# A change to a kernel

A Trainium2 kernel in raw Bass. Each change is traced through the code before it is run; then its result is given, and at the end why.

## The inputs

From the reference program:

~~~python
kernel_name = 'mk_gnn_resnorm_d1_gnn_r32_1c1727'
_drawn_inputs = setup_inputs
def setup_inputs(seed: int=0):
    np.random.seed(seed)
    _w = jnp.asarray
    def _rec_inputs():
        import jax
        import jax.numpy as jnp
        _gk = jax.random.key(seed)
        x = -0.001812 + 1 * jax.random.normal(jax.random.fold_in(_gk, 1), (3125, 32), jnp.float32)
        _s = jax.random.randint(jax.random.fold_in(_gk, 2), (25000,), 0, 3125, jnp.int32)
        _d = jax.random.randint(jax.random.fold_in(_gk, 3), (25000,), 0, 3125, jnp.int32)
        _loop = jnp.arange(3125, dtype=jnp.int32)
        src = jnp.concatenate([_s, _d, _loop])
        dst = jnp.concatenate([_d, _s, _loop])
        _o = jnp.argsort(dst, stable=True)
        src = src[_o]
        dst = dst[_o]
        edge_attr_10 = jax.random.uniform(jax.random.fold_in(_gk, 12), (53125, 10), jnp.float32, 0.0, 0.999998)
        edge_attr_3 = 0.00158508 + 0.999651 * jax.random.normal(jax.random.fold_in(_gk, 13), (53125, 3), jnp.float32)
        edge_weight = jax.random.uniform(jax.random.fold_in(_gk, 14), (53125,), jnp.float32, 0.0, 0.999997)
        return (x, src, dst, edge_attr_10, edge_attr_3, edge_weight)
    x, src, dst, edge_attr_10, edge_attr_3, edge_weight = _rec_inputs()
    def _L0_gnn_setup():
        import jax, jax.numpy as jnp
        import numpy as np
        SQRT3 = 3.0 ** 0.5
        def _mlp(emb, w1, w2):
            h = jax.nn.relu(emb @ w1 / jnp.sqrt(jnp.float32(w1.shape[0])))
            return h @ w2 / jnp.sqrt(jnp.float32(w2.shape[0]))
        key = jax.random.key(seed)
        ks = jax.random.split(key, 10)
        N, E = (10000, 5000)
        x = jax.random.normal(ks[0], (N, 32), jnp.float32)
        edge_src = jax.random.randint(ks[1], (E,), 0, N)
        edge_dst = jax.random.randint(ks[2], (E,), 0, N)
        edge_vec = jax.random.normal(ks[3], (E, 3), jnp.float32)
        emb = jax.random.uniform(ks[4], (E, 10), jnp.float32)
        norm = jax.random.uniform(ks[5], (E,), jnp.float32)
        fc1_w1 = jax.random.normal(ks[6], (10, 16), jnp.float32)
        fc1_w2 = jax.random.normal(ks[7], (16, 512), jnp.float32)
        fc2_w1 = jax.random.normal(ks[8], (10, 16), jnp.float32)
        fc2_w2 = jax.random.normal(ks[9], (16, 384), jnp.float32)
        return dict(x=x, edge_src=edge_src, edge_dst=edge_dst, edge_vec=edge_vec, emb=emb, norm=norm, num_nodes=N, fc1_w1=fc1_w1, fc1_w2=fc1_w2, fc2_w1=fc2_w1, fc2_w2=fc2_w2)
    _L0_gnn_all = _L0_gnn_setup()
    _L0_gnn_in = {k: v for k, v in _L0_gnn_all.items() if k in ('fc1_w1', 'fc1_w2', 'fc2_w1', 'fc2_w2')}
    del _L0_gnn_all
    return {'x': x, 'src': src, 'dst': dst, 'edge_attr_10': edge_attr_10, 'edge_attr_3': edge_attr_3, 'edge_weight': edge_weight, 'L0_gnn_fc1_w1': _L0_gnn_in['fc1_w1'], 'L0_gnn_fc1_w2': _L0_gnn_in['fc1_w2'], 'L0_gnn_fc2_w1': _L0_gnn_in['fc2_w1'], 'L0_gnn_fc2_w2': _L0_gnn_in['fc2_w2']}
def setup_inputs(seed=0):
    import zlib
    import numpy as np
    out = dict(_drawn_inputs(seed))
    spreads = {}
    factors = {}
    for name, (base, spread) in spreads.items():
        noise = np.random.default_rng([zlib.crc32(name.encode()), seed]).standard_normal(out[name].shape)
        drawn = base * np.exp(spread * noise) if base else spread * noise
        out[name] = jnp.asarray(drawn.astype(out[name].dtype))
    for name, factor in factors.items():
        out[name] = (out[name] * factor).astype(out[name].dtype)
    return out
~~~

## The kernel

This version passes the check below. Parts that the changes do not touch are left out, as marked.

~~~python
import math
from contextlib import ExitStack
import concourse.bass as bass
from concourse import mybir
F32 = mybir.dt.float32
BF16 = mybir.dt.bfloat16
I32 = mybir.dt.int32
ALU = mybir.AluOpType
ACT = mybir.ActivationFunctionType
AX = mybir.AxisListType
N = 3125
E = 53125
D = 32
TE = 128
T = 4
BE = TE * T
NB = -(-E // BE)
EP = NB * BE
TILES = NB * T
WIN = 42
PARTS = 3
OH = 10
P = 125
NT = N // P
OC = 40
HID = 10
SB = 12
SUPERS = -(-NB // SB)
CHUNK = 32 * NT
CA = 16
TA = CA * T
HALVES = ((0, 13), (13, NT))
SQRT3 = math.sqrt(3.0)
EPS = 1e-5
def program(nc, xp, xt, src_t, dst_t, base_t, bases_row, emb, vec_t, wgt, w1, w2a, w2b, out):
    ctx = ExitStack()
    with ctx:
        def sb(name, shape, dt=F32):
            return ctx.enter_context(nc.sbuf_tensor(name, shape, dt))
        def sem(name):
            return ctx.enter_context(nc.semaphore(name))
# ... lines 42 to 61 left out
        no_rows = sb("no_rows", [WIN, PARTS, D], BF16)
        src_i = sb("src_i", [128, TILES], I32)
        dst_i = sb("dst_i", [128, TILES], I32)
        dst_f = sb("dst_f", [128, TILES])
        base_i = sb("base_i", [128, NB], I32)
        base_f = sb("base_f", [128, NB])
        bases = sb("bases", [1, NB], I32)
        place = sb("place", [128, TILES], BF16)
        wgt_s = sb("wgt_s", [128, TILES])
        r4 = sb("r4", [128, TILES, 4])
        ext = sb("ext", [128, 1])
        misfits = sb("misfits", [1, 1], I32)
        e_dram = nc.dram_tensor("e_dram", (PARTS, NB * HID, BE), BF16, kind="Internal").ap()
        x_dram = nc.dram_tensor("x_dram", (PARTS, N + WIN, D), BF16, kind="Internal").ap()
        xs_r = [sb(f"xs{n}", [128, T, D]) for n in range(4)]
        window_r = [sb(f"window{n}", [WIN, PARTS, D], BF16) for n in range(3)]
        oh_r = [sb(f"oh{n}", [128, T, WIN], BF16) for n in range(OH)]
        oht_r = [sb(f"oht{n}", [WIN, BE], BF16) for n in range(2)]
        emb_r = [sb(f"emb{n}", [96, BE], BF16) for n in range(3)]
        e_in = sb("e_in", [SB * HID, BE])
        e_rest = sb("e_rest", [SB * HID, BE])
        e_part = sb("e_part", [SB * HID, PARTS, BE], BF16)
        fe_r = [sb(f"fe{n}", [128, T, 4, 32]) for n in range(2)]
        along_r = [sb(f"along{n}", [128, T, 3, 16]) for n in range(2)]
        f_r = [sb(f"f{n}", [128, BE]) for n in range(2)]
        h1_r = [sb(f"h1_{n}", [128, BE]) for n in range(2)]
        h2_r = [sb(f"h2_{n}", [128, BE]) for n in range(3)]
        p_s = sb("p_s", [128, 4, BE])
        z_s = sb("z_s", [128, 4, BE])
        u_r = [sb(f"u{n}", [128, BE]) for n in range(2)]
        v_s = sb("v_s", [128, BE], BF16)
        m1 = sb("m1", [128, T, 4, 16])
        m2 = sb("m2", [128, T, 2, 16])
        gsc = sb("gsc", [128, T, 16])
        m4 = sb("m4", [128, T, 3, 8])
        m5_r = [sb(f"m5_{n}", [128, T, 3, 8]) for n in range(2)]
        ohs_r = [sb(f"ohs{n}", [128, T, WIN]) for n in range(2)]
        acc = sb("acc", [128, 4 * CHUNK])
        eo_all = sb("eo_all", [128, NB, T, OC])
        late = eo_all[:].rearrange("p b t c -> p (b t c)")
        at = [20 * T * OC]
        def early(rows, size):
            first = at[0]
            at[0] += size
            assert at[0] <= NB * T * OC
            return late[0:rows, first:first + size]
        xt_s = early(P, NT * D).rearrange("p (m c) -> p m c", m=NT)
        x_rest = early(P, NT * D).rearrange("p (m c) -> p m c", m=NT)
        x_part = early(P, PARTS * NT * D // 2).bitcast(BF16).rearrange("p (n m c) -> p n m c", n=PARTS, m=NT)
        vt = early(128, 3 * TILES).rearrange("p (e k) -> p e k", k=3)
        n2_t = early(128, TILES)
        nrm_t = early(128, TILES)
        inv_t = early(128, TILES)
        tmp_t = early(128, TILES)
        place_f = early(128, TILES)
        bad = early(128, TILES)
        w1_s = early(96, 2 * 128).rearrange("p (n c) -> p n c", n=2)
        w1_mid = early(96, 128).bitcast(BF16).rearrange("p (n c) -> p n c", n=2)
        w2a_s = early(128, 2 * 128).rearrange("p (n c) -> p n c", n=2)
        xd = sb("xd", [128, T, D])
        dst_w = sb("dst_w", [128, T])
        eo_s = z_s[:, 0, 0:T * D].rearrange("p (t d) -> p t d", t=T)
        oh_w = z_s[:, 1:3, :].rearrange("p a e -> p (a e)")[:, 0:T * P].rearrange("p (t m) -> p t m", t=T)
        centre = sb("centre", [128, D])
        xt_n = sb("xt_n", [128, CHUNK])
        yn = sb("yn", [128, NT, D])
        sq = sb("sq", [128, NT, D])
        st = sb("st", [128, 6, NT])
        ps = ctx.enter_context(nc.psum_tensor("ps", [128, 8, 512], F32))
        f_ps = ps[:, 4, :]
        s2_ps = ps[:, 5, :]
        h1_ps = ps[:, 5, :]
        rows_ps = ps[:, 4, 0:T * D].rearrange("p (t d) -> p t d", t=T)
        h2_ps = ps[:, 6, :]
        v_ps = ps[:, 7, :]
        node_ps = ps[:, 6, 0:WIN]
        oht_ps = ps[0:WIN, 6, :].bitcast(BF16)[:, 0:BE]
        turned_ps = ps[:, 7, :]
        last_ps = ps[:, 0, :]
        src_loaded = sem("src_loaded")
        xt_loaded = sem("xt_loaded")
        vect_loaded = sem("vect_loaded")
        dst_loaded = sem("dst_loaded")
        bases_loaded = sem("bases_loaded")
        weights_loaded = sem("weights_loaded")
        wgt_loaded = sem("wgt_loaded")
        nodes_loaded = sem("nodes_loaded")
        pool_consts = sem("pool_consts")
        zeroed = sem("zeroed")
        acc_zeroed = sem("acc_zeroed")
        setup_step = sem("setup_step")
        consts_ready = sem("consts_ready")
        rep_step = sem("rep_step")
        misfit_parts = sem("misfit_parts")
        misfit_sum = sem("misfit_sum")
        misfits_ready = sem("misfits_ready")
        warm_set = sem("warm_set")
        n2_ready = sem("n2_ready")
        r4_step = sem("r4_step")
        norm_ready = sem("norm_ready")
        x_part_ready = sem("x_part_ready")
        x_rest_ready = sem("x_rest_ready")
        x_stored = sem("x_stored")
        weights_ready = sem("weights_ready")
        place_ready = sem("place_ready")
        r4_ready = sem("r4_ready")
        gathered = [sem(f"gathered{n}") for n in range(4)]
        rows_final = sem("rows_final")
        dst_gathered = sem("dst_gathered")
        window_loaded = [sem(f"window_loaded{n}") for n in range(3)]
        emb_loaded = [sem(f"emb_loaded{n}") for n in range(3)]
        e_loaded = sem("e_loaded")
        e_part_ready = sem("e_part_ready")
        e_rest_ready = sem("e_rest_ready")
        e_stored = sem("e_stored")
        emb_zeroed = sem("emb_zeroed")
        oh_made = sem("oh_made")
        oht_turned = sem("oht_turned")
        oht_copied = sem("oht_copied")
        rows_done = sem("rows_done")
        rows_copied = sem("rows_copied")
        fe_copied = sem("fe_copied")
        directed = sem("directed")
        along_done = sem("along_done")
        f_turned = sem("f_turned")
        f_copied = sem("f_copied")
        h1_done = sem("h1_done")
        h2_done = sem("h2_done")
        h1_ready = sem("h1_ready")
        h2_ready = sem("h2_ready")
        g_done = sem("g_done")
        p_done = sem("p_done")
        s1_step = sem("s1_step")
        v_step = sem("v_step")
        rep_done = sem("rep_done")
        z_done = sem("z_done")
        s2_done = sem("s2_done")
        u_ready = sem("u_ready")
        tr_done = sem("tr_done")
        fin_step = sem("fin_step")
        gsc_done = sem("gsc_done")
        tanh_done = sem("tanh_done")
        vec_step = sem("vec_step")
        e_free = sem("e_free")
        weighed = sem("weighed")
        eo_done = sem("eo_done")
        ohs_ready = sem("ohs_ready")
        node_done = sem("node_done")
        acc_done = sem("acc_done")
        fb_step = sem("fb_step")
        fb_turn = sem("fb_turn")
        fb_oh = sem("fb_oh")
        fb_mm = sem("fb_mm")
        sums_ready = sem("sums_ready")
        nodes_summed = sem("nodes_summed")
        nodes_turned = sem("nodes_turned")
        squared = sem("squared")
        ln_step = sem("ln_step")
        var_ready = sem("var_ready")
        std_ready = sem("std_ready")
        y_ready = sem("y_ready")
        stored = sem("stored")
        block = ctx.enter_context(nc.Block())
        def real(m):
            return 0 <= m < NB
        STEPS = range(-5, NB + 1)
        @block.sync
        def _(sp):
            def load_window(m):
                if m >= 3:
                    sp.wait_ge(rows_done, m - 2)
                base = sp.value_load(bases[0:1, m:m + 1], min_val=0, max_val=N - 1)
                sp.dma_start(window_r[m % 3][:], x_dram[:, bass.ds(base, WIN), :].rearrange("n m c -> m n c")
                             ).then_inc(window_loaded[m % 3], 16)
            def load_emb(m):
                sp.wait_ge(e_stored, 16 * (m // SB + 1))
                if m >= 3:
                    sp.wait_ge(h2_done, m - 2)
                for first in (0, 32, 64):
                    sp.dma_start(emb_r[m % 3][first:first + PARTS * HID], e_dram[:, m * HID:m * HID + HID, :]
                                 ).then_inc(emb_loaded[m % 3], 16)
            def load_super(q):
                rows = min(SB, NB - SB * q) * HID
                if q >= 1:
                    sp.wait_ge(e_part_ready, PARTS * q)
                sp.dma_start(e_in[0:rows], emb[SB * HID * q:SB * HID * q + rows, :]).then_inc(e_loaded, 16)
            def store_super(q):
                rows = min(SB, NB - SB * q) * HID
                sp.wait_ge(e_part_ready, PARTS * (q + 1))
                sp.dma_start(e_dram[:, SB * HID * q:SB * HID * q + rows, :].rearrange("n r e -> r n e"), e_part[0:rows]
                             ).then_inc(e_stored, 16)
            sp.dma_start(src_i[:, 0:TA], src_t[:, 0:TA]).then_inc(src_loaded, 16)
            sp.dma_start(xt_s, xp.rearrange("(p m) c -> p m c", p=P)).then_inc(xt_loaded, 16)
            load_super(0)
            sp.dma_start(bases[:], bases_row).then_inc(bases_loaded, 16)
            sp.dma_start(w1_s, w1).then_inc(weights_loaded, 16)
            sp.dma_start(w2a_s, w2a).then_inc(weights_loaded, 16)
            sp.dma_start(w_z[:].rearrange("p n c -> p (n c)"), w2b).then_inc(weights_loaded, 16)
            sp.wait_ge(zeroed, 1)
            sp.dma_start(x_dram[:, N:N + WIN, :].rearrange("n m c -> m n c"), no_rows[:]).then_inc(x_stored, 16)
            for n in range(PARTS):
                sp.wait_ge(x_part_ready, n + 1)
                sp.dma_start(x_dram[n, 0:N, :].rearrange("(p m) c -> p m c", p=P), x_part[:, n, :, :]).then_inc(x_stored, 16)
            sp.wait_ge(bases_loaded, 16)
            sp.wait_ge(x_stored, 64)
            load_window(0)
            load_window(1)
            sp.wait_ge(emb_zeroed, 3)
            load_window(2)
            load_emb(1)
            load_window(3)
            sp.dma_start(vt[:, TA:TILES, :], vec_t[:, TA:TILES, :]).then_inc(vect_loaded, 16)
            sp.dma_start(src_i[:, TA:TILES], src_t[:, TA:TILES]).then_inc(src_loaded, 16)
            load_emb(2)
            sp.dma_start(wgt_s[:], wgt).then_inc(wgt_loaded, 16)
            for i in STEPS:
                if i == 3:
                    sp.dma_start(xt_n[:], xt).then_inc(nodes_loaded, 16)
                if real(i + 5) and i + 5 >= 4:
                    load_window(i + 5)
                if i >= 1 and i % SB == 1 and i // SB + 1 < SUPERS:
                    load_super(i // SB + 1)
                if i >= 6 and i % SB == 6 and i // SB + 1 < SUPERS:
                    store_super(i // SB + 1)
                if real(i + 3) and i + 3 >= 3:
                    load_emb(i + 3)
            sp.wait_ge(y_ready, 1)
            first, end = HALVES[0]
            sp.dma_start(out.rearrange("(p m) d -> p m d", p=P)[:, first:end, :], yn[0:P, first:end, :]).then_inc(stored, 16)
            sp.wait_ge(stored, 32)
        @block.gpsimd
        def _(pool):
            def gather(m, first, end):
                n = m % 4
                if first == 0 and m >= 4:
                    pool.wait_ge(fe_copied, m - 3)
                if first == 0 and m == CA:
                    pool.wait_ge(src_loaded, 32)
                for t in range(first, end):
                    nc.gpsimd.indirect_dma_start(
                        xs_r[n][:, t, :], None, xp, bass.IndirectOffsetOnAxis(src_i[:, m * T + t:m * T + t + 1], axis=0)
                    ).then_inc(gathered[n], 16)
            def rows_at_destinations(m):
                if m >= 1:
                    pool.wait_ge(rows_final, m)
                for t in range(T):
                    nc.gpsimd.indirect_dma_start(
                        xd[:, t, :], None, xp, bass.IndirectOffsetOnAxis(dst_i[:, m * T + t:m * T + t + 1], axis=0)
                    ).then_inc(dst_gathered, 16)
                pool.wait_ge(dst_gathered, 16 * T * (m + 1))
                pool.wait_ge(rows_copied, m + 1)
                nc.gpsimd.tensor_copy(fe_r[m % 2][:, :, :, 8:16],
                                      xd[:].rearrange("p t (g u) -> p t g u", u=8)).then_inc(rows_final, 1)
            def rest_of_emb(q, n):
                rows = min(SB, NB - SB * q) * HID
                pool.wait_ge(e_part_ready, PARTS * q + n + 1)
                if n == 0:
                    nc.gpsimd.tensor_tensor(e_rest[0:rows], e_in[0:rows], e_part[0:rows, 0, :], ALU.subtract
                                            ).then_inc(e_rest_ready, 1)
                else:
                    nc.gpsimd.tensor_tensor(e_part[0:rows, 2, :], e_rest[0:rows], e_part[0:rows, 1, :], ALU.subtract
                                            ).then_inc(e_part_ready, 1)
            def later_emb(i):
                if i >= 3 and i % SB == 3 and i // SB + 1 < SUPERS:
                    rest_of_emb(i // SB + 1, 0)
                if i >= 4 and i % SB == 4 and i // SB + 1 < SUPERS:
                    rest_of_emb(i // SB + 1, 1)
            def directions(m):
                fe = fe_r[m % 2]
                r = r4[:, T * m:T * m + T, 1:4].unsqueeze(3).to_broadcast([128, T, 3, 16])
                pool.wait_ge(fe_copied, m + 1)
                pool.wait_ge(rows_copied, m + 1)
                pool.wait_ge(rows_final, m + 1)
                if m >= 2:
                    pool.wait_ge(along_done, m - 1)
                if m == CA:
                    pool.wait_ge(r4_ready, 2)
                nc.gpsimd.tensor_tensor(along_r[m % 2][:], fe[:, :, 1:4, 0:16], r, ALU.mult)
                nc.gpsimd.tensor_tensor(fe[:, :, 1:4, 16:32], fe[:, :, 0:1, 0:16].to_broadcast([128, T, 3, 16]), r,
                                        ALU.mult).then_inc(directed, 1)
# ... lines 342 to 373 left out
            with pool.Else():
                pool.sem_inc(rows_final, NB)
                for i in STEPS:
                    if i < 1:
# ... lines 378 to 387 left out
                        if i >= -1:
                            gather(i + 5, 0, T)
                    else:
                        if real(i + 5):
                            gather(i + 5, 0, 3)
# ... lines 393 to 398 left out
        def _(act):
            def tanhs(k):
                act.wait_ge(gsc_done, k + 1)
                nc.scalar.activation(eo_all[:, k, :, 0:16], gsc[:], ACT.Tanh).then_inc(tanh_done, 1)
            def copy_oht(m):
                act.wait_ge(oht_turned, m + 1)
                if m >= 2:
                    act.wait_ge(rows_done, m - 1)
                nc.scalar.copy(oht_r[m % 2][:], oht_ps).then_inc(oht_copied, 1)
            def copy_f(m):
                act.wait_ge(f_turned, m + 1)
                if m >= 2:
                    act.wait_ge(g_done, m - 1)
                nc.scalar.copy(f_r[m % 2][:], f_ps).then_inc(f_copied, 1)
            def copy_u(k):
                act.wait_ge(s2_done, k + 1)
                if k >= 2:
                    act.wait_ge(tr_done, k - 1)
                nc.scalar.copy(u_r[k % 2][:], s2_ps).then_inc(u_ready, 1)
            def copy_sources(m):
                act.wait_ge(gathered[m % 4], 16 * T * (m // 4 + 1))
                if m >= 2:
                    act.wait_ge(f_turned, m - 1)
                nc.scalar.copy(fe_r[m % 2][:, :, :, 0:8], xs_r[m % 4][:].rearrange("p t (g u) -> p t g u", u=8)
                               ).then_inc(fe_copied, 1)
            def copy_rows(m):
                act.wait_ge(rows_done, m + 1)
                if m >= 2:
                    act.wait_ge(f_turned, m - 1)
                nc.scalar.copy(fe_r[m % 2][:, :, :, 8:16], rows_ps.rearrange("p t (g u) -> p t g u", u=8)
                               ).then_inc(rows_copied, 1)
            def copy_one_hot(k):
                act.wait_ge(oh_made, k + 1)
                if k >= 2:
                    act.wait_ge(node_done, k - 1)
                nc.scalar.copy(ohs_r[k % 2][:], oh_r[k % OH][:]).then_inc(ohs_ready, 1)
            def part_of_v(m, n):
                act.wait_ge(s1_step, 3 * m + n + 1)
                nc.scalar.copy(v_s[:], v_ps).then_inc(v_step, 1)
            def hidden_1(m):
                act.wait_ge(h1_done, m + 1)
                if m >= 2:
                    act.wait_ge(p_done, m - 1)
                nc.scalar.activation(h1_r[m % 2][:], h1_ps, ACT.Relu, scale=1.0 / math.sqrt(10.0)).then_inc(h1_ready, 1)
            def hidden_2(m):
                act.wait_ge(h2_done, m + 1)
                if m >= 3:
                    act.wait_ge(z_done, m - 2)
                nc.scalar.activation(h2_r[m % 3][:], h2_ps, ACT.Relu, scale=1.0 / math.sqrt(10.0)).then_inc(h2_ready, 1)
            def part_of_emb(q, n):
                rows = min(SB, NB - SB * q) * HID
                if n == 0:
                    act.wait_ge(e_loaded, 16 * (q + 1))
                    if q >= 1:
                        act.wait_ge(e_stored, 16 * q)
                else:
                    act.wait_ge(e_rest_ready, q + 1)
                nc.scalar.copy(e_part[0:rows, n, :], (e_in if n == 0 else e_rest)[0:rows]).then_inc(e_part_ready, 1)
            def later_emb(i):
                if i >= 3 and i % SB == 3 and i // SB + 1 < SUPERS:
                    part_of_emb(i // SB + 1, 0)
                if i >= 4 and i % SB == 4 and i // SB + 1 < SUPERS:
                    part_of_emb(i // SB + 1, 1)
            act.dma_start(vt[:, 0:TA, :], vec_t[:, 0:TA, :]).then_inc(vect_loaded, 16)
            act.dma_start(dst_i[:], dst_t).then_inc(dst_loaded, 16)
            act.dma_start(base_i[:], base_t).then_inc(dst_loaded, 16)
            act.wait_ge(warm_set, 1)
            nc.scalar.activation(warmed[:], warm[:], ACT.Sqrt)
            act.wait_ge(n2_ready, 1)
            nc.scalar.activation(nrm_t[:, 0:TA], n2_t[:, 0:TA], ACT.Sqrt).then_inc(norm_ready, 1)
            for n in range(PARTS):
                if n == 0:
                    act.wait_ge(xt_loaded, 16)
                else:
                    act.wait_ge(x_rest_ready, n)
                nc.scalar.copy(x_part[:, n, :, :], xt_s if n == 0 else x_rest).then_inc(x_part_ready, 1)
                if n < 2:
                    part_of_emb(0, n)
            act.wait_ge(e_part_ready, PARTS)
            act.dma_start(e_dram[:, 0:SB * HID, :].rearrange("n r e -> r n e"), e_part[0:SB * HID]).then_inc(e_stored, 16)
            copy_oht(0)
            act.wait_ge(emb_zeroed, 1)
            act.wait_ge(e_stored, 16)
            for first in (0, 32, 64):
                act.dma_start(emb_r[0][first:first + PARTS * HID], e_dram[:, 0:HID, :]).then_inc(emb_loaded[0], 16)
            for i in STEPS:
                if real(i):
                    hidden_2(i)
                if real(i):
                    part_of_v(i, 0)
                if real(i + 1):
                    hidden_1(i + 1)
                if real(i):
                    part_of_v(i, 1)
                if real(i + 3) and i < 2:
                    copy_sources(i + 3)
                if real(i + 3):
                    copy_rows(i + 3)
                if real(i + 3) and i >= 2:
                    copy_sources(i + 3)
                if real(i + 4) and i + 4 >= 1:
                    copy_oht(i + 4)
                if real(i):
                    part_of_v(i, 2)
                if real(i - 3):
                    tanhs(i - 3)
                if real(i - 1):
                    copy_u(i - 1)
                if real(i + 2):
                    copy_f(i + 2)
                if real(i - 4):
                    copy_one_hot(i - 4)
                later_emb(i)
                if i == 2:
                    act.wait_ge(n2_ready, 2)
                    nc.scalar.activation(nrm_t[:, TA:TILES], n2_t[:, TA:TILES], ACT.Sqrt).then_inc(norm_ready, 1)
            copy_one_hot(NB - 3)
            tanhs(NB - 2)
            copy_one_hot(NB - 2)
            tanhs(NB - 1)
            copy_one_hot(NB - 1)
            nc.scalar.activation(warmed[:], warm[:], ACT.Sqrt)
            for n, (first, end) in enumerate(HALVES):
                act.wait_ge(nodes_turned, n + 1)
                nc.scalar.activation(sq[:, first:end, :], yn[:, first:end, :], ACT.Square).then_inc(squared, 1)
            act.wait_ge(var_ready, 1)
            nc.scalar.activation(st[:, 2, :], st[:, 1, :], ACT.Sqrt).then_inc(std_ready, 1)
            first, end = HALVES[1]
            act.wait_ge(y_ready, 2)
            act.dma_start(out.rearrange("(p m) d -> p m d", p=P)[:, first:end, :], yn[0:P, first:end, :]).then_inc(stored, 16)
        @block.vector
        def _(dve):
            setup = [0]
            def link(ins):
                setup[0] += 1
                ins.then_inc(setup_step, 1)
                dve.wait_ge(setup_step, setup[0])
            def one_hot(m):
                nc.vector.tensor_tensor(oh_r[m % OH][:], rank[:].unsqueeze(1).to_broadcast([128, T, WIN]),
                                        place[:, T * m:T * m + T].unsqueeze(2).to_broadcast([128, T, WIN]),
                                        ALU.is_equal).then_inc(oh_made, 1)
            def rest_of_x(n):
                dve.wait_ge(x_part_ready, n + 1)
                nc.vector.tensor_tensor(x_rest, xt_s if n == 0 else x_rest, x_part[:, n, :, :], ALU.subtract).then_inc(x_rest_ready, 1)
            def directions(step, first, end):
                part = slice(first, end)
                if step == 0:
                    dve.wait_ge(vect_loaded, 16 if first == 0 else 32)
                    return nc.vector.tensor_tensor(r4[:, part, 1:4], vt[:, part], vt[:, part], ALU.mult)
                if step == 1:
                    return nc.vector.tensor_reduce(n2_t[:, part], r4[:, part, 1:4], AX.X, ALU.add)
                if step == 2:
                    dve.wait_ge(norm_ready, 1 if first == 0 else 2)
                    return nc.vector.reciprocal(inv_t[:, part], nrm_t[:, part])
                if step == 3:
                    return nc.vector.tensor_tensor(tmp_t[:, part], n2_t[:, part], inv_t[:, part], ALU.mult)
                if step == 4:
                    return nc.vector.tensor_tensor(tmp_t[:, part], tmp_t[:, part], inv_t[:, part], ALU.mult)
                if step == 5:
                    return nc.vector.tensor_scalar(tmp_t[:, part], tmp_t[:, part], -0.5, 1.5, ALU.mult, ALU.add)
                if step == 6:
                    return nc.vector.tensor_tensor(inv_t[:, part], inv_t[:, part], tmp_t[:, part], ALU.mult)
                return nc.vector.tensor_tensor(r4[:, part, 1:4], vt[:, part],
                                               inv_t[:, part].unsqueeze(2).to_broadcast([128, end - first, 3]), ALU.mult)
            nc.vector.memset(warm[:], 1.0).then_inc(warm_set, 1)
            nc.vector.memset(r4[:, :, 0:1], 1.0).then_inc(setup_step, 1)
            setup[0] += 1
            dve.wait_ge(pool_consts, 5)
            link(nc.vector.tensor_copy(ident_h[:], ident[:]))
            link(nc.vector.tensor_copy(rank[:], rank_i[:]))
            nc.vector.memset(acc[:], 0.0).then_inc(acc_zeroed, 1)
            link(directions(0, 0, TA))
            directions(1, 0, TA).then_inc(n2_ready, 1)
            for step in range(2, 7):
                link(directions(step, 0, TA))
            directions(7, 0, TA).then_inc(r4_ready, 1)
            rest_of_x(0)
            dve.wait_ge(dst_loaded, 32)
            link(nc.vector.tensor_copy(dst_f[:], dst_i[:]))
            link(nc.vector.tensor_copy(base_f[:], base_i[:]))
            dve.wait_ge(x_rest_ready, 1)
            rest_of_x(1)
            link(nc.vector.tensor_tensor(place_f.rearrange("p (b t) -> p b t", t=T), dst_f[:].rearrange("p (b t) -> p b t", t=T),
                                         base_f[:].unsqueeze(2).to_broadcast([128, NB, T]), ALU.subtract))
            nc.vector.tensor_copy(place[:], place_f).then_inc(place_ready, 1)
            dve.wait_ge(place_ready, 1)
            one_hot(0)
            one_hot(1)
            one_hot(2)
            link(nc.vector.tensor_scalar(bad, place_f, float(WIN), None, ALU.is_ge))
            link(nc.vector.scalar_tensor_tensor(out=bad, in0=place_f, scalar=0.0, in1=bad, op0=ALU.is_lt, op1=ALU.add))
            nc.vector.tensor_reduce(ext[:], bad, AX.X, ALU.add).then_inc(misfit_parts, 1)
            c1, c2 = 0.25 / math.sqrt(32.0), 1.0 / 16.0
            dve.wait_ge(weights_loaded, 48)
            link(nc.vector.tensor_copy(w_first[:], w1_s))
            dve.wait_ge(misfit_sum, 1)
            nc.vector.tensor_copy(misfits[:], ps[0:1, 7, 0:1]).then_inc(misfits_ready, 1)
            link(nc.vector.tensor_tensor(w1_s, w1_s, w_first[:], ALU.subtract))
            link(nc.vector.tensor_copy(w1_mid, w1_s))
            nc.vector.tensor_copy(w_first[32:64], w1_mid[32:64]).then_inc(weights_ready, 1)
            nc.vector.tensor_tensor(w_first[64:96], w1_s[64:96], w1_mid[64:96], ALU.subtract).then_inc(weights_ready, 1)
            link(nc.vector.tensor_scalar(w_f[:], w2a_s[:, 1, :], c1 * SQRT3, None, ALU.mult))
            nc.vector.scalar_tensor_tensor(out=w_f[:], in0=w2a_s[:, 0, :], scalar=c1, in1=w_f[:], op0=ALU.mult,
                                           op1=ALU.add).then_inc(weights_ready, 1)
            one_hot(3)
            link(nc.vector.tensor_reduce(sel_w[:], ident[:].rearrange("p (j c) -> p c j", j=16), AX.X, ALU.add))
            link(nc.vector.memset(sum_m[:, 3:4, :], 0.0))
            nc.vector.tensor_copy(sum_m[:, 0:3, :], sel_w[:].unsqueeze(1).to_broadcast([128, 3, 8])).then_inc(consts_ready, 1)
            link(nc.vector.tensor_reduce(of_group[:], ident[:].rearrange("p (g c) -> p g c", g=4), AX.X, ALU.add))
            link(nc.vector.tensor_reduce(of_part[:], ident[:].rearrange("p (g n c) -> p n g c", g=4, n=4), AX.XY, ALU.add))
            nc.vector.tensor_scalar(less[1][:], ident[:], of_part[:, 2:3], -1.0, ALU.mult, ALU.mult).then_inc(rep_step, 1)
            link(nc.vector.tensor_tensor(of_part[:, 0:1], of_part[:, 0:1], of_part[:, 1:2], ALU.add))
            link(nc.vector.tensor_tensor(of_part[:, 1:2], of_part[:, 1:2], of_part[:, 2:3], ALU.add))
            link(nc.vector.tensor_tensor(of_part[:, 0:1], of_part[:, 0:1], of_part[:, 2:3], ALU.add))
# ... lines 613 to 616 left out
            def late_constants():
                link(nc.vector.tensor_scalar(w_z[:], w_z[:], c2, None, ALU.mult))
                nc.vector.tensor_scalar(w_z[:, 0, 16:24], w_z[:, 0, 16:24], SQRT3, None, ALU.mult).then_inc(weights_ready, 1)
                nc.vector.tensor_copy(iota[:], iota_i[:]).then_inc(consts_ready, 1)
                link(nc.vector.tensor_reduce(strip_sum[:], ident[:].rearrange("p (g c) -> p c g", g=4), AX.X, ALU.add))
                nc.vector.tensor_scalar(centre[:], strip_sum[:], -1.0 / D, None, ALU.add).then_inc(consts_ready, 1)
            def products(m):
                dve.wait_ge(g_done, m + 1)
                dve.wait_ge(h1_ready, m + 1)
                nc.vector.tensor_tensor(p_s[:], ps[:, 0:4, :], h1_r[m % 2][:].unsqueeze(1).to_broadcast([128, 4, BE]),
                                        ALU.mult).then_inc(p_done, 1)
            def base_of(k):
                if k == 0:
                    dve.wait_ge(bases_loaded, 16)
                return dve.value_load(bases[0:1, k:k + 1], min_val=0, max_val=N - 1)
            def accumulate(k, base):
                dve.wait_ge(node_done, k + 1)
                if k == 0:
                    dve.wait_ge(acc_zeroed, 1)
                nodes = acc[:, bass.ds(base, WIN)]
                nc.vector.tensor_tensor(nodes, nodes, node_ps, ALU.add).then_inc(acc_done, 1)
            def gated(k):
                gates = eo_all[:, k, :, 0:16]
                dve.wait_ge(tanh_done, k + 1)
                if k == 0:
                    dve.wait_ge(wgt_loaded, 16)
                nc.vector.tensor_tensor(gates, gates, wgt_s[:, T * k:T * k + T].unsqueeze(2).to_broadcast([128, T, 16]),
                                        ALU.mult).then_inc(weighed, 1)
            def outputs(k):
                dve.wait_ge(weighed, k + 1)
                nc.vector.tensor_tensor(eo_all[:, k, :, 16:OC].rearrange("p t (u k) -> p t k u", k=3), m5_r[k % 2][:],
                                        eo_all[:, k, :, 0:8].unsqueeze(2).to_broadcast([128, T, 3, 8]),
                                        ALU.mult).then_inc(eo_done, 1)
            def sum_along(m):
                dve.wait_ge(directed, m + 1)
                nc.vector.tensor_reduce(fe_r[m % 2][:, :, 0, 16:32], along_r[m % 2][:].rearrange("p t k u -> p t u k"), AX.X, ALU.add
                                        ).then_inc(along_done, 1)
            def products2(k):
                dve.wait_ge(rep_done, k + 1)
                dve.wait_ge(h2_ready, k + 1)
                nc.vector.tensor_tensor(z_s[:], ps[:, 0:4, :], h2_r[k % 3][:].unsqueeze(1).to_broadcast([128, 4, BE]),
                                        ALU.mult).then_inc(z_done, 1)
            def gates(k):
                dve.wait_ge(tr_done, k + 1)
                if k == 0:
                    dve.wait_ge(r4_ready, 1)
                if k == CA:
                    dve.wait_ge(r4_ready, 2)
                e_ps = (last_ps if k == NB - 1 else turned_ps).rearrange("p (t g c) -> p t g c", t=T, g=4)
                r = r4[:, T * k:T * k + T, 1:4].unsqueeze(3).to_broadcast([128, T, 3, 8])
                nc.vector.tensor_tensor(m4[:], e_ps[:, :, 0:1, 16:24].to_broadcast([128, T, 3, 8]), r,
                                        ALU.mult).then_inc(vec_step, 1)
                r = r4[:, T * k:T * k + T, :].unsqueeze(3).to_broadcast([128, T, 4, 16])
                nc.vector.tensor_tensor(m1[:], e_ps[:, :, :, 0:16], r, ALU.mult).then_inc(fin_step, 1)
                dve.wait_ge(vec_step, k + 1)
                nc.vector.tensor_tensor(m5_r[k % 2][:], m4[:], e_ps[:, :, 1:4, 16:24], ALU.add).then_inc(e_free, 1)
            def gate_sums(k):
                dve.wait_ge(fin_step, 2 * k + 1)
                nc.vector.tensor_tensor(m2[:], m1[:, :, 0:2, :], m1[:, :, 2:4, :], ALU.add).then_inc(fin_step, 1)
                dve.wait_ge(fin_step, 2 * k + 2)
                nc.vector.tensor_tensor(gsc[:], m2[:, :, 0, :], m2[:, :, 1, :], ALU.add).then_inc(gsc_done, 1)
            for i in STEPS:
                if real(i):
                    products(i)
                if real(i - 3):
                    gates(i - 3)
                if real(i - 1):
                    products2(i - 1)
                if real(i - 5):
                    base = base_of(i - 5)
                if real(i - 4):
                    gated(i - 4)
                if real(i - 5):
                    accumulate(i - 5, base)
                if real(i - 3):
                    gate_sums(i - 3)
                if real(i - 4):
                    outputs(i - 4)
                if real(i + 2):
                    sum_along(i + 2)
                if real(i + 5) and i + 5 >= 4:
                    one_hot(i + 5)
                if i == 0:
                    late_constants()
                for step, at_step in enumerate((0, 1, 3, 4, 5, 6, 7, 8)):
                    if i == at_step:
                        if step >= 1 and step != 2:
                            dve.wait_ge(r4_step, step if step < 2 else step - 1)
                        ins = directions(step, TA, TILES)
                        if step == 1:
                            ins.then_inc(n2_ready, 1)
                        elif step == 7:
                            ins.then_inc(r4_ready, 1)
                        else:
                            ins.then_inc(r4_step, 1)
            a, b, c, d = range(NB - 4, NB)
            gates(c)
            gated(b)
            gate_sums(c)
            outputs(b)
            gates(d)
            base = base_of(a)
            gated(c)
            gate_sums(d)
            outputs(c)
            accumulate(a, base)
            base = base_of(b)
            accumulate(b, base)
            flag = dve.value_load(misfits[0:1, 0:1], min_val=0, max_val=EP)
            gated(d)
            outputs(d)
            for k in (c, d):
                base = base_of(k)
                accumulate(k, base)
            with dve.If(flag):
                dve.wait_ge(acc_done, NB)
                nc.vector.memset(acc[:], 0.0).then_inc(fb_step, 1)
                dve.wait_ge(fb_step, 1)
                with dve.Fori(0, NB) as i:
                    nc.vector.tensor_copy(dst_w[:], dst_f[:, bass.ds(i * T, T)]).then_inc(fb_step, 1)
                    nc.vector.tensor_copy(eo_s, eo_all[:, bass.ds(i, 1), :, 8:OC].rearrange("p b t d -> p (b t) d")
                                          ).then_inc(fb_step, 1)
                    dve.wait_ge(fb_step, i * (2 + 2 * NT) + 3)
                    dve.sem_inc(fb_turn, 1)
                    with dve.Fori(0, NT) as m:
                        nc.vector.tensor_tensor(oh_w, iota[:].unsqueeze(1).to_broadcast([128, T, P]),
                                                dst_w[:].unsqueeze(2).to_broadcast([128, T, P]), ALU.is_equal).then_inc(fb_oh, 1)
                        dve.wait_ge(fb_oh, i * NT + m + 1)
                        nc.vector.tensor_scalar(dst_w[:], dst_w[:], -float(P), None, ALU.add).then_inc(fb_step, 1)
                        dve.wait_ge(fb_mm, i * NT + m + 1)
                        nodes = acc[0:D, bass.ds(m * P, P)]
                        nc.vector.tensor_tensor(nodes, nodes, ps[0:D, 0, 0:P], ALU.add).then_inc(fb_step, 1)
                        dve.wait_ge(fb_step, i * (2 + 2 * NT) + m * 2 + 5)
                nc.vector.engine_nop().then_inc(sums_ready, 1)
            with dve.Else():
                dve.wait_ge(acc_done, NB)
                nc.vector.engine_nop().then_inc(sums_ready, 1)
            turned = [0]
            def chain(ins):
                turned[0] += 1
                ins.then_inc(ln_step, 1)
                dve.wait_ge(ln_step, turned[0])
            dve.wait_ge(nodes_summed, 1)
            for first, end in HALVES:
                nc.vector.transpose(yn[:, first:end, :].rearrange("p m d -> p (m d)"),
                                    ps[:, 2:4, 0:CHUNK // 2].rearrange("p h (q m) -> p m h q", m=NT)[:, first:end]
                                    ).then_inc(nodes_turned, 1)
            for n, (first, end) in enumerate(HALVES):
                dve.wait_ge(squared, n + 1)
                ins = nc.vector.tensor_reduce(st[:, 5, first:end], sq[:, first:end, :], AX.X, ALU.add)
                if n == 0:
                    turned[0] += 1
                    ins.then_inc(ln_step, 1)
                else:
                    chain(ins)
            nc.vector.tensor_scalar(st[:, 1, :], st[:, 5, :], 1.0 / D, EPS, ALU.mult, ALU.add).then_inc(var_ready, 1)
# ... lines 773 to 783 left out
        def _(pe):
            def turn_one_hot(m):
                pe.wait_ge(oh_made, m + 1)
                if m >= 1:
                    pe.wait_ge(oht_copied, m)
                if m >= 4:
                    pe.wait_ge(h2_ready, m - 3)
                if m >= 9:
                    pe.wait_ge(acc_done, m - 8)
                for t in range(T):
                    last = nc.tensor.transpose(oht_ps[:, TE * t:TE * t + TE], oh_r[m % OH][:, t, :], ident_h[:])
                last.then_inc(oht_turned, 1)
            def turn_features(m):
                pe.wait_ge(along_done, m + 1)
                pe.wait_ge(rows_copied, min(m + 2, NB))
                for t in range(T):
                    last = nc.tensor.transpose(f_ps[:, TE * t:TE * t + TE],
                                               fe_r[m % 2][:, t].rearrange("p g c -> p (g c)"), ident[:])
                last.then_inc(f_turned, 1)
            def sum_1(m):
                pe.wait_ge(p_done, m + 1)
                if m == 0:
                    pe.wait_ge(consts_ready, 1)
                    pe.wait_ge(rep_step, 6)
                if m >= 3:
                    pe.wait_ge(e_free, m - 2)
                for g in range(4):
                    last = nc.tensor.matmul(v_ps[32 * g:32 * g + 32], sum_m[:].rearrange("p n c -> p (n c)"), p_s[:, g, :],
                                            start=True, stop=True)
                last.then_inc(s1_step, 1)
            def less_part(m, n):
                pe.wait_ge(v_step, 3 * m + n + 1)
                nc.tensor.matmul(v_ps, less[n][:], v_s[:], start=False, stop=True, skip_group_check=True).then_inc(s1_step, 1)
            def sum_2(k):
                pe.wait_ge(z_done, k + 1)
                if k == 0:
                    pe.wait_ge(weights_ready, 4)
                    pe.wait_ge(consts_ready, 3)
                pe.wait_ge(h1_ready, min(k + 3, NB))
                for g in range(4):
                    last = nc.tensor.matmul(s2_ps[32 * g:32 * g + 32], w_z[:, min(g, 1), :], z_s[:, g, :],
                                            start=True, stop=True)
                last.then_inc(s2_done, 1)
            def over_nodes(k):
                pe.wait_ge(eo_done, k + 1)
                if k + 6 > NB:
                    pe.wait_ge(ohs_ready, k + 1)
                    pe.wait_ge(acc_done, k)
                pe.wait_ge(h2_ready, min(k + 6, NB))
                for t in range(T):
                    last = nc.tensor.matmul(node_ps[32 * t:32 * t + 32], eo_all[:, k, t, 8:OC], ohs_r[k % 2][:, t, :],
                                            start=True, stop=True)
                last.then_inc(node_done, 1)
            def repeat(k):
                pe.wait_ge(p_done, min(k + 2, NB))
                pe.wait_ge(v_step, 3 * k + 3)
                for g in range(4):
                    last = nc.tensor.matmul(ps[:, g, :], rep_m[32 * g:32 * g + 32, g].rearrange("p j c -> p (j c)"), v_s[32 * g:32 * g + 32],
                                            start=True, stop=True)
                last.then_inc(rep_done, 1)
            def rows(m):
                pe.wait_ge(window_loaded[m % 3], 16 * (m // 3 + 1))
                pe.wait_ge(oht_copied, m + 1)
                if m == 1:
                    pe.wait_ge(rows_copied, 1)
                if m >= 2:
                    pe.wait_ge(f_copied, m - 1)
                for t in range(T):
                    for n in range(PARTS):
                        last = nc.tensor.matmul(rows_ps[:, t, :], oht_r[m % 2][:, TE * t:TE * t + TE],
                                                window_r[m % 3][:, n, :], start=(n == 0), stop=(n == PARTS - 1))
                last.then_inc(rows_done, 1)
            def turn(k):
                pe.wait_ge(u_ready, k + 1)
                bank = 0 if k == NB - 1 else 7
                if k < NB - 1:
                    pe.wait_ge(v_step, 3 * min(k + 3, NB))
                if 1 <= k < NB - 1:
                    pe.wait_ge(e_free, k)
                for t in range(T):
                    last = nc.tensor.transpose(ps[:, bank, TE * t:TE * t + TE], u_r[k % 2][:, TE * t:TE * t + TE], ident[:])
                last.then_inc(tr_done, 1)
            def hidden_1(m):
                pe.wait_ge(emb_loaded[m % 3], 48 * (m // 3 + 1))
                if m >= 3:
                    pe.wait_ge(u_ready, m - 2)
                nc.tensor.matmul(h1_ps, w_first[:, 0, :], emb_r[m % 3][:], start=True, stop=True).then_inc(h1_done, 1)
            def hidden_2(m):
                pe.wait_ge(oht_copied, min(m + 4, NB))
                if m + 3 >= NB:
                    pe.wait_ge(acc_done, m - 5)
                nc.tensor.matmul(h2_ps, w_first[:, 1, :], emb_r[m % 3][:], start=True, stop=True).then_inc(h2_done, 1)
            def first_layer(m):
                pe.wait_ge(f_copied, m + 1)
                if m >= 2:
                    pe.wait_ge(z_done, m - 1)
                for g in range(4):
                    last = nc.tensor.matmul(ps[:, g, :], w_f[32 * g:32 * g + 32], f_r[m % 2][32 * g:32 * g + 32],
                                            start=True, stop=True)
                last.then_inc(g_done, 1)
            def misfits_of_all():
                pe.wait_ge(pool_consts, 5)
                pe.wait_ge(misfit_parts, 1)
                nc.tensor.matmul(ps[0:1, 7, 0:1], ext[:], ones[:], start=True, stop=True).then_inc(misfit_sum, 1)
            def keep_warm(n):
                for _ in range(n):
                    nc.tensor.matmul(ps[:, 1, 0:128], ident[:], ident[:], start=True, stop=True)
            def nodes_themselves():
                pe.wait_ge(nodes_loaded, 16)
                for h in range(2):
                    for g in range(4):
                        nc.tensor.matmul(ps[32 * g:32 * g + 32, 2 + h, 0:CHUNK // 2], centre[32 * g:32 * g + 32],
                                         xt_n[32 * g:32 * g + 32, h * CHUNK // 2:(h + 1) * CHUNK // 2], start=True, stop=False)
# ... lines 897 to 958 left out
def kernel(x, src, dst, edge_attr_10, edge_attr_3, edge_weight,
# ... lines 960 to 964 left out
    def padded(a, fill):
        a = np.asarray(a)
        tail = np.empty((EP - E,) + a.shape[1:], a.dtype)
        tail[:] = fill
        return np.concatenate([a, tail])
    def by_tile(a):
        return a.reshape((TILES, TE) + a.shape[1:]).swapaxes(0, 1)
    x, src, dst = (np.asarray(a) for a in (x, src, dst))
    w11, w12, w21, w22 = (np.asarray(a) for a in (L0_gnn_fc1_w1, L0_gnn_fc1_w2, L0_gnn_fc2_w1, L0_gnn_fc2_w2))
# ... lines 974 to 979 left out
    w1[:, 0:PARTS * HID, 0] = np.tile(np.repeat(w11, 8, axis=1), (PARTS, 1))
    w1[:, 0:PARTS * HID, 1] = np.tile(np.repeat(w21, 8, axis=1), (PARTS, 1))
# ... lines 982 to 987 left out
    w2b = np.zeros((128, 2, 4, 8), w22.dtype)
    for n, kind in enumerate((2, 0, 4)):
        w2b[:, 0, n], w2b[:, 1, n] = second[kind], second[kind + 1]
    xt = np.zeros((4 * CHUNK, D), x.dtype)
    xt[0:N] = x
    given = {"xp": xp, "xt": xt.reshape(4, CHUNK, D).swapaxes(1, 2).reshape(128, CHUNK), "src_t": by_tile(src_p), "dst_t": by_tile(dst_p),
             "base_t": np.repeat(base[None], 128, axis=0), "bases_row": base[None],
             "emb": padded(edge_attr_10, 0.0).reshape(NB, BE, HID).swapaxes(1, 2).reshape(NB * HID, BE), "vec_t": by_tile(vec_p), "wgt": by_tile(wgt_p),
             "w1": w1.reshape(96, 2, 128), "w2a": w2a.reshape(128, 2, 128), "w2b": w2b.reshape(128, 64)}
    arrays, args = {}, {}
    for name, a in given.items():
        a = np.ascontiguousarray(a)
        arrays[f"in_{name}"] = a
        args[name] = nc.dram_tensor(f"in_{name}", a.shape, mybir.dt.from_np(a.dtype), kind="ExternalInput").ap()
    args["out"] = nc.dram_tensor("out_y", (N, D), F32, kind="ExternalOutput").ap()
# ... lines 1003 to 1006 left out
~~~

## The check

Each version is built for the chip and then run in the instruction-level simulator with its race detector on. The run must end, and the outputs must be finite and agree with the reference within bounds. A version can fail by a data race, a semaphore race, a deadlock, NaN or inf, wrong values, a read of memory that it has not written, or a refusal by the build. The simulator fills memory that was never written with NaN and refuses most reads of bytes that still belong to an earlier tile.

## Change 1, to the kernel above

~~~diff
--- before.py
+++ after.py
@@ -257,6 +257,7 @@
             sp.dma_start(w1_s, w1).then_inc(weights_loaded, 16)
             sp.dma_start(w2a_s, w2a).then_inc(weights_loaded, 16)
             sp.dma_start(w_z[:].rearrange("p n c -> p (n c)"), w2b).then_inc(weights_loaded, 16)
+            sp.dma_start(vt[:, TA:TILES, :], vec_t[:, TA:TILES, :]).then_inc(vect_loaded, 16)
             sp.wait_ge(zeroed, 1)
             sp.dma_start(x_dram[:, N:N + WIN, :].rearrange("n m c -> m n c"), no_rows[:]).then_inc(x_stored, 16)
             for n in range(PARTS):
@@ -270,7 +271,6 @@
             load_window(2)
             load_emb(1)
             load_window(3)
-            sp.dma_start(vt[:, TA:TILES, :], vec_t[:, TA:TILES, :]).then_inc(vect_loaded, 16)
             sp.dma_start(src_i[:, TA:TILES], src_t[:, TA:TILES]).then_inc(src_loaded, 16)
             load_emb(2)
             sp.dma_start(wgt_s[:], wgt).then_inc(wgt_loaded, 16)
@@ -509,7 +509,7 @@
                 if real(i - 4):
                     copy_one_hot(i - 4)
                 later_emb(i)
-                if i == 2:
+                if i == -2:
                     act.wait_ge(n2_ready, 2)
                     nc.scalar.activation(nrm_t[:, TA:TILES], n2_t[:, TA:TILES], ACT.Sqrt).then_inc(norm_ready, 1)
             copy_one_hot(NB - 3)
@@ -698,7 +698,7 @@
                     one_hot(i + 5)
                 if i == 0:
                     late_constants()
-                for step, at_step in enumerate((0, 1, 3, 4, 5, 6, 7, 8)):
+                for step, at_step in enumerate((-2, -2, 0, 0, 0, 1, 1, 1)):
                     if i == at_step:
                         if step >= 1 and step != 2:
                             dve.wait_ge(r4_step, step if step < 2 else step - 1)
~~~

### Trace

1. The diff, hunk by hunk.
 - Hunk 1 issues the load of `vt[:, TA:TILES, :]` (increment 16 on `vect_loaded`) on the SP queue right after the three weight loads, before `sp.wait_ge(zeroed, 1)`.
 - Hunk 2 removes that load from its place after `load_window(3)`.
 - Hunk 3 moves ACT's wait for `n2_ready` 2 and its Sqrt over `n2_t[:, TA:TILES]` from step 2 to step -2.
 - Hunk 4 moves DVE's eight second-half steps to steps -2, -2, 0, 0, 0, 1, 1, 1. They touch `vt`, `r4`, `n2_t`, `nrm_t`, `inv_t`, `tmp_t`, `vect_loaded`, `n2_ready`, `r4_step`, `norm_ready`, `r4_ready`.

2. Numbers: BE = 512, NB = 104, TILES = 416, TA = 64. The moved load covers tiles 64..415 and ACT's load covers 0..63, so the bytes are disjoint. Both lie in the early part of `eo_all`, from block 20 on, and the second half finishes use sooner than before. The moved load reads an input tensor only, so its source needs no producer.

3. Hunk 4, waits. Step 0 at i=-2 waits `vect_loaded` 32 and raises `r4_step` to 1. Step 1 waits `r4_step` 1 and raises `n2_ready` to 2. Step 2 at i=0 waits `norm_ready` 2 and raises `r4_step` to 2. Step 3 waits for 2 and makes 3; step 4 waits for 3 and makes 4. At i=1, step 5 waits for 4, step 6 for 5, step 7 for 6. `link` used `setup_step` for the first half, so these counts start at 0. The chain is complete.

4. Can hunk 3 deadlock? At i=-2 ACT has issued `copy_sources(1)`, `copy_rows(1)`, `copy_oht(2)` and `copy_f(0)` before waiting for `n2_ready` 2. DVE reaches step 1 after `sum_along(0)`, which needs `directed` 1, fed by `fe_copied` 1 and `rows_copied` 1 from ACT's step -3. `copy_f(0)` needs `along_done` 1 and `rows_copied` 2, both before the wait. DVE needs nothing from ACT after that wait in order to reach step 1. At i=0 DVE's `products(0)` needs `h1_ready` 1, issued by ACT at i=-1, after its Sqrt; no cycle appears.

5. Consumers of the second half first wait `r4_ready` 2 at block CA = 16, long after i=1. The `r4` columns written are 1:4 of tiles 64 and up, while earlier blocks read tiles below 64. This closes.

6. Now hunk 1: who can meet the two waits on `vect_loaded`? ACT's first instruction is `act.dma_start(vt[:, 0:TA, :], vec_t[:, 0:TA, :]).then_inc(vect_loaded, 16)`. DVE's first-half test is `dve.wait_ge(vect_loaded, 16 if first == 0 else 32)`. In the old place, SP had passed `load_window(3)`, whose `sp.wait_ge(rows_done, m - 2)` asks for `rows_done` 1. That needs `oht_copied` 1, which needs `oh_made` 1 from `one_hot(0)`, issued by DVE after its wait for 16. So the second increment could not begin until the first wait had passed.

7. In the new place, what precedes the load on SP? Loads of `src_i`, `xt_s`, `load_super(0)`, `bases` and the weights. `load_super(0)` skips its wait since q = 0, and none of the others waits. Nothing therefore orders SP's load after ACT's completion or after DVE's wait. Either DMA may supply the 16, or a mixture of both may: the Trainium skill, on why a DMA increments its semaphore by 16, says that two in-flight DMAs sharing one semaphore let a wait pass before the first has landed, and asks for one semaphore per in-flight slot.

8. Does another line shield DVE's read of `vt[:, 0:64]`? Before `directions(0, 0, TA)` DVE waits on `pool_consts` 5 and `setup_step` only; the printed code shows no tie from these to ACT's load. SP's load being larger and later in its queue makes a late arrival likely, but gives no order. For contrast, `weights_loaded` 48 and `dst_loaded` 32 wait for the full sums, and `vect_loaded` 32 is likewise safe.

9. Weighing: the arithmetic chain, liveness and overlay all close. The wait for 16 on `vect_loaded` can be met by either of two unordered increments, on every schedule as a matter of ordering. The possible stale read of `vt` is its consequence and ranks second. The forecast is a semaphore race at that wait.

Verdict before the run: it fails with a semaphore race (chance of passing: 4 in 100).

### Result

The version failed with a semaphore race.

~~~text
SemaphoreRace: SP (I-59) increments semaphore 102:vect_loaded from 16 to 32 and is not ordered after DVE (I-11263)'s wait for it >= 16, which can be met by Activation (I-7866) (incremented it to 16) and also by this update: on hardware the wait may pass after either.
~~~

## Trying a fix

Steps 6 and 7 found it: SP (I-59) is the moved load of vt[:, TA:TILES, :], Activation (I-7866) the first load, and DVE (I-11263) the wait for 16. A separate semaphore for the second load keeps the early issue and makes each wait count one source.

~~~diff
--- before.py
+++ after.py
@@ -142,4 +142,5 @@
         xt_loaded = sem("xt_loaded")
         vect_loaded = sem("vect_loaded")
+        vect_rest_loaded = sem("vect_rest_loaded")
         dst_loaded = sem("dst_loaded")
         bases_loaded = sem("bases_loaded")
@@ -258,5 +259,5 @@
             sp.dma_start(w2a_s, w2a).then_inc(weights_loaded, 16)
             sp.dma_start(w_z[:].rearrange("p n c -> p (n c)"), w2b).then_inc(weights_loaded, 16)
-            sp.dma_start(vt[:, TA:TILES, :], vec_t[:, TA:TILES, :]).then_inc(vect_loaded, 16)
+            sp.dma_start(vt[:, TA:TILES, :], vec_t[:, TA:TILES, :]).then_inc(vect_rest_loaded, 16)
             sp.wait_ge(zeroed, 1)
             sp.dma_start(x_dram[:, N:N + WIN, :].rearrange("n m c -> m n c"), no_rows[:]).then_inc(x_stored, 16)
@@ -544,5 +545,5 @@
                 part = slice(first, end)
                 if step == 0:
-                    dve.wait_ge(vect_loaded, 16 if first == 0 else 32)
+                    dve.wait_ge(vect_loaded if first == 0 else vect_rest_loaded, 16)
                     return nc.vector.tensor_tensor(r4[:, part, 1:4], vt[:, part], vt[:, part], ALU.mult)
                 if step == 1:
~~~

Each semaphore now has one increment of 16 and one wait for 16, over exactly the tiles that its load fills. One more semaphore should fit. The second r4_ready increment now precedes DVE's wait for 1 in gates(0), but it follows the first increment in DVE's order. The r4_step chain and ACT's earlier wait close. Left-out lines that may use vect_loaded or r4_ready are the remaining risk, and a small one. Chance of passing: 88 in 100.

The patched version passed the check.

The run confirms that the patched version passes; it was not run on a chip. The patch cures the fault: each wait for 16 now counts one load, with no order added and no overlap or part of the change given up. Hunks 3 and 4 passed together with the early load, so no run tested any of them alone. The try's forecast rested in part on left-out lines, which the printed code cannot settle. The printed code shows no other place to mend.

## Why change 1 failed

The deciding rule is in the message and in the Trainium skill's DMA page: with two DMAs sharing a semaphore, early completions of one can fill the other's count, so a wait for a partial sum needs an order that keeps the uncounted increment behind the wait, or behind the increments that the wait counts. In the passing kernel `load_window(3)` kept the second load behind DVE's wait through its own wait for `rows_done` 1. A chip could therefore read part of `vt[:, 0:TA]` before it lands (not run).

The trace in hindsight. The forecast of a semaphore race was right. Steps 6 and 7 decided it: step 6 found the order that `load_window(3)` had given, and step 7 found no wait before the new place. On recount, NB 104, TILES 416, TA 64 and the `r4_step` values 1 to 6 agree with the code. Step 8 limited itself to the printed code; the message confirms that SP's update is not ordered after DVE's wait, and says nothing of another tie from ACT's load to DVE's read. The patched version keeps the schedule of hunks 3 and 4, with the Sqrt at step -2, so its pass bears out steps 3 to 5 for that combination.

To carry over. When a DMA is issued earlier, check every semaphore it shares with another instruction: where a wait counts less than the full sum, each increment that it does not count must be ordered after the wait or after the increments that it does count, or must go to a semaphore of its own.
